# A change to a kernel

A Trainium2 kernel in raw Bass. Each change is traced through the code before it is run; then its result is given, and at the end why.

## The inputs

From the reference program:

~~~python
kernel_name = 'mk_macaron_d1_jaxref_r8_4761d8'
_drawn_inputs = setup_inputs
def setup_inputs(seed: int=0):
    np.random.seed(seed)
    _w = jnp.asarray
    def _L0_attn_setup():
        import jax, jax.numpy as jnp
        import numpy as np
        B, S, D = (2, 256, 256)
        H = 16
        HD = D // H
        key = jax.random.key(seed)
        ks = jax.random.split(key, 6)
        s = 1.0 / np.sqrt(D)
        return {'inputs': jax.random.normal(ks[0], (B, S, D), dtype=jnp.float32), 'w_q': jax.random.normal(ks[1], (D, D), dtype=jnp.float32) * s, 'w_k': jax.random.normal(ks[2], (D, D), dtype=jnp.float32) * s, 'w_v': jax.random.normal(ks[3], (D, D), dtype=jnp.float32) * s, 'w_o': jax.random.normal(ks[4], (D, D), dtype=jnp.float32) * s, 'b_o': jax.random.normal(ks[5], (D,), dtype=jnp.float32) * 0.02}
    _L0_attn_in = _L0_attn_setup()
    def _L0_ffn_setup():
        import jax, jax.numpy as jnp
        import numpy as np
        NUM_EXPERTS = 8
        TOP_K = 2
        key = jax.random.key(seed)
        ks = jax.random.split(key, 5)
        B, L, D, H = (2, 256, 256, 512)
        return {'layer_input': jax.random.normal(ks[0], (B, L, D), jnp.float32), 'router_weight': jax.random.normal(ks[1], (NUM_EXPERTS, D), jnp.float32) * 0.02, 'w_in': jax.random.normal(ks[2], (NUM_EXPERTS, 2 * H, D), jnp.float32) * 0.02, 'w_out': jax.random.normal(ks[3], (NUM_EXPERTS, D, H), jnp.float32) * 0.02, 'bias': jax.random.normal(ks[4], (D,), jnp.float32) * 0.02}
    _L0_ffn_in = _L0_ffn_setup()
    _d = {'L0_attn_inputs': _L0_attn_in['inputs'], 'L0_attn_w_q': _L0_attn_in['w_q'], 'L0_attn_w_k': _L0_attn_in['w_k'], 'L0_attn_w_v': _L0_attn_in['w_v'], 'L0_attn_w_o': _L0_attn_in['w_o'], 'L0_attn_b_o': _L0_attn_in['b_o'], 'L0_ffn_router_weight': _L0_ffn_in['router_weight'], 'L0_ffn_w_in': _L0_ffn_in['w_in'], 'L0_ffn_w_out': _L0_ffn_in['w_out'], 'L0_ffn_bias': _L0_ffn_in['bias']}
    _x0 = _d['L0_attn_inputs']
    _d['L0_attn_inputs'] = jax.random.normal(jax.random.fold_in(jax.random.key(seed), 1), (4, 256, 256), dtype=_x0.dtype)
    del _x0
    return _d
def setup_inputs(seed=0):
    import zlib
    import numpy as np
    out = dict(_drawn_inputs(seed))
    spreads = {}
    factors = {'L0_attn_b_o': 2.732,
     'L0_ffn_router_weight': 3.912,
     'L0_ffn_w_in': 3.387,
     'L0_ffn_w_out': 3.394}
    for name, (base, spread) in spreads.items():
        noise = np.random.default_rng([zlib.crc32(name.encode()), seed]).standard_normal(out[name].shape)
        drawn = base * np.exp(spread * noise) if base else spread * noise
        out[name] = jnp.asarray(drawn.astype(out[name].dtype))
    for name, factor in factors.items():
        out[name] = (out[name] * factor).astype(out[name].dtype)
    return out
~~~

## The kernel

This version passes the check below. Parts that the changes do not touch are left out, as marked.

~~~python
# ... lines 1 to 4 stand in the diff
ACT = mybir.ActivationFunctionType
F32 = mybir.dt.float32
# ... lines 7 to 12 stand in the diff
T = BATCH * SEQ
TILES = T // P
DK = D // P
E, TOPK, H = 8, 2, 512
HK = H // P
HEADS, HD = 16, 16
HPC = P // HD
VW = HD + 1
BLOCKS = (TOPK * T + E * (P - 1)) // P
EVEN, ODD = (BLOCKS + 1) // 2, BLOCKS // 2
PAIRS = TOPK * TILES
NEG = -1.0e30
AHEAD = 4
# ... lines 26 to 31 stand in the diff
        def sb(name, shape, dt=F32):
            return ctx.enter_context(nc.sbuf_tensor(name, shape, dt))
        def sem(name):
            return ctx.enter_context(nc.semaphore(name))
# ... lines 36 to 44 stand in the diff
        ident = sb("ident", [P, P])
        ident_b = sb("ident_b", [P, P], BF16)
        neg_mask = sb("neg_mask", [P, P], BF16)
        before = sb("before", [P, P], F16)
        ones = sb("ones", [P, P], F16)
        col = sb("col", [P, P])
        rev = sb("rev", [P, E])
        block_edge = sb("block_edge", [P, E])
        expert_before = sb("expert_before", [P, E, E])
        block_no = sb("block_no", [P, BLOCKS])
        pair_id = sb("pair_id", [P, PAIRS])
        trash_id = sb("trash_id", [P, BLOCKS])
# ... lines 57 to 64 stand in the diff
        rstd = sb("rstd", [P, TILES])
        logits = sb("logits", [P, TILES, E])
        logits2 = sb("logits2", [P, TILES, E])
        top = sb("top", [P, TOPK, TILES])
        hit = sb("hit", [P, TILES, E])
        first = sb("first", [P, TILES])
# ... lines 71 to 75 left out
        gate = sb("gate", [P, TOPK, TILES])
        over_edge = sb("over_edge", [P, E, E])
        n_blocks = sb("n_blocks", [P, E])
        first_block = sb("first_block", [P, E])
        end_block = sb("end_block", [P, E])
        place = sb("place", [P, TILES, E])
        placed = sb("placed", [P, TOPK, TILES, E])
        slot = sb("slot", [P, PAIRS])
# ... lines 84 to 92 stand in the diff
        scatter_row = sb("scatter_row", [P, BLOCKS], I32)
        gather_row = sb("gather_row", [P, BLOCKS], I32)
# ... lines 95 to 128 stand in the diff
        xnT_in_psum = sem("xnT_in_psum")
        xnT_ready = sem("xnT_ready")
        bias_added = sem("bias_added")
        x_added = sem("x_added")
# ... lines 133 to 137 left out
        ranks_done = sem("ranks_done")
        hot_ready = sem("hot_ready")
        pairs_done = sem("pairs_done")
# ... lines 141 to 147 stand in the diff
        g_done = sem("g_done")
        gT_in_psum = sem("gT_in_psum")
        gT_ready = sem("gT_ready")
# ... lines 151 to 156 stand in the diff
        k_done = sem("k_done")
        q_ready = sem("q_ready")
        k_ready = sem("k_ready")
# ... lines 160 to 171 left out
        o_done = sem("o_done")
        attn_added = sem("attn_added")
        block = ctx.enter_context(nc.Block())
        def after_first(f, j, n):
            return f or not isinstance(j, int) or j >= n
        def bc(ap, axis, shape):
            return ap.unsqueeze(axis).to_broadcast(shape)
        x_rows = x_in.rearrange("b (j p) d -> p (b j) d", p=P)
        out_rows = out.rearrange("b (j p) d -> p (b j) d", p=P)
        xn_rows = xn_dram.rearrange("(i p) d -> p i d", p=P)
# ... lines 182 to 210 stand in the diff
            def then(ins):
                steps[0] += 1
                ins.then_inc(const_step, 1)
                pool.wait_ge(const_step, steps[0])
            def iota(t, pattern, base, mult):
# ... lines 216 to 231 left out
            iota(pair_id[:, :].rearrange("p (k i) -> p k i", k=TOPK), [[T, TOPK], [P, TILES]], 1, 1)
            iota(trash_id[:, :], [[P, BLOCKS]], TOPK * T + 1, 1)
            then(pool.memset(neg_mask[:, :], 0.0))
            select(neg_mask[:, :], [[-1, P]], 0, 1, ALU.is_ge, NEG)
            then(pool.tensor_copy(ident_b[:, :], ident[:, :]))
# ... lines 237 to 248 stand in the diff
                    .then_inc(bias_added, 1)
            def gather(f, j):
                if f or j >= 2:
                    pool.wait_ge(xT_in_psum, f * BLOCKS + max(j - 1, 0))
                pool.indirect_dma_start(out=xb[j % 2][:, :], out_offset=None, in_=xn_dram,
                                        in_offset=bass.IndirectOffsetOnAxis(ap=gather_row[:, j:j + 1], axis=0))\
                    .then_inc(gathered[j % 2], 16)
            def scatter(f, j):
                pool.wait_ge(y_copied, f * BLOCKS + j + 1)
                pool.indirect_dma_start(out=y_dram, in_=y[j % 2][:, :], in_offset=None,
                                        out_offset=bass.IndirectOffsetOnAxis(ap=scatter_row[:, j:j + 1], axis=0))\
# ... lines 260 to 279 stand in the diff
                    if h >= 4:
                        pool.wait_ge(scores_done, b * HEADS + (h - 3))
                    pool.tensor_tensor(k_head[h % 4][:, :], kT[:, h // HPC, :],
                                       head_mask[:, h % HPC:h % HPC + 1].to_broadcast([P, SEQ]), ALU.mult).then_inc(k_head_ready, 1)
            ffn(1)
        @block.scalar
        def _(act):
            def turn_out(phase):
                for pair in range(TILES // 2):
                    act.wait_ge(xnT_in_psum, 4 * phase + pair + 1)
# ... lines 290 to 315 stand in the diff
                copy_xT(f, 1, 1)
# ... lines 317 to 322 stand in the diff
                for j in range(PEELED):
                    body(j, j % 2, j // 2)
                with act.Fori(0, LOOPED) as i:
                    for u in range(2):
                        body(i * 2 + (PEELED + u), (PEELED + u) % 2, i + (PEELED + u) // 2)
                for j in range(AFTER, BLOCKS):
# ... lines 329 to 335 stand in the diff
                    .then_inc(v_ready, 1)
            with act.Fori(0, BATCH) as b:
                act.wait_ge(q_done, b + 1)
                act.activation(qT[:, :, :], bank[7][:, :].rearrange("p (k t) -> p k t", k=DK), ACT.Copy,
                               scale=1.0 / SEQ ** 0.5).then_inc(q_ready, 1)
                for t in range(HEADS + 2):
                    if t < HEADS:
                        act.wait_ge(max_done, b * HEADS + (t + 1))
                        if t >= 3:
                            act.wait_ge(probsT_done, b * HEADS + (t - 2))
# ... lines 346 to 349 left out
                    if t >= 2 and t % 2:
                        h = t - 2
                        act.wait_ge(probsT_done, b * HEADS + (h + 1))
                        if h >= 2:
                            act.wait_ge(pv_done, b * HEADS + (h - 1))
                        act.activation(probsT[1][:, :, :], bank[4][:, 0:3 * P].rearrange("p (k t) -> p k t", k=3),
                                       ACT.Copy).then_inc(probsT_odd, 1)
# ... lines 357 to 361 left out
        def _(dve):
            steps = [0]
            def then(ins):
# ... lines 365 to 390 stand in the diff
                    then(dve.tensor_reduce(top[:, k, :], values[:, :, :], AX_X, ALU.max))
                    then(dve.tensor_tensor(hit[:, :, :], values[:, :, :], bc(top[:, k, :], 2, te), ALU.is_equal))
                    then(dve.tensor_tensor(hit[:, :, :], hit[:, :, :], bc(rev[:, :], 1, te), ALU.mult))
                    then(dve.tensor_reduce(first[:, :], hit[:, :, :], AX_X, ALU.max))
                    then(dve.tensor_tensor(choice[:, k, :, :], bc(rev[:, :], 1, te), bc(first[:, :], 2, te), ALU.is_equal))
                    if k == 0:
                        then(dve.scalar_tensor_tensor(logits2[:, :, :], choice[:, 0, :, :], -3.0e38, logits[:, :, :],
# ... lines 398 to 403 stand in the diff
                then(dve.tensor_reduce(n_blocks[:, :], over_edge[:, :, :], AX_X, ALU.add))
                then(dve.tensor_tensor(over_edge[:, :, :], expert_before[:, :, :], bc(n_blocks[:, :], 1, [P, E, E]), ALU.mult))
                then(dve.tensor_reduce(first_block[:, :], over_edge[:, :, :], AX_X, ALU.add))
                then(dve.tensor_tensor(end_block[:, :], first_block[:, :], n_blocks[:, :], ALU.add))
# ... lines 408 to 416 left out
                then(dve.tensor_tensor(blk_hot[:, :, :], bc(blk_i[:, :], 2, [P, PAIRS, BLOCKS]),
                                       bc(block_no[:, :], 1, [P, PAIRS, BLOCKS]), ALU.is_equal))
                then(dve.tensor_tensor(blk_pair[:, :, :], blk_hot[:, :, :], bc(pair_id[:, :], 2, [P, PAIRS, BLOCKS]), ALU.mult))
                dve.tensor_tensor(row_hot[:, :, :], bc(row_i[:, :], 2, [P, PAIRS, P]), bc(col[:, :], 1, [P, PAIRS, P]),
                                  ALU.is_equal).then_inc(hot_ready, 1)
                then(dve.tensor_tensor(past[:, :, :], bc(end_block[:, :], 1, [P, BLOCKS, E]),
# ... lines 423 to 428 stand in the diff
                then(dve.scalar_tensor_tensor(scatter_row[:, :], pair_of[:, :], 1.0, empty[:, :], ALU.subtract, ALU.add))
# ... lines 430 to 477 stand in the diff
                dve.tensor_copy(kT[:, :, :], bank[3][:, :].rearrange("p (k t) -> p k t", k=DK)).then_inc(k_ready, 1)
                for t in range(HEADS + 2):
                    if t < HEADS:
                        dve.wait_ge(scores_done, b * HEADS + (t + 1))
                        if t >= 4:
                            dve.wait_ge(probs_ready, b * HEADS + (t - 3))
# ... lines 484 to 486 left out
                    if t >= 2 and t % 2 == 0:
                        h = t - 2
                        dve.wait_ge(probsT_done, b * HEADS + (h + 1))
                        if h >= 2:
                            dve.wait_ge(pv_done, b * HEADS + (h - 1))
                        dve.tensor_copy(probsT[0][:, :, :], bank[3][:, 0:3 * P].rearrange("p (k t) -> p k t", k=3))\
                            .then_inc(probsT_even, 1)
                dve.wait_ge(pv_done, b * HEADS + HEADS)
                for qt in range(2):
                    cv = bank[5 + qt][:, 0:HEADS * VW].rearrange("p (h w) -> p h w", w=VW)
                    ins = dve.reciprocal(inv_sum[:, qt, :], cv[:, :, HD])
                ins.then_inc(inv_ready, 1)
                dve.wait_ge(inv_ready, b + 1)
                for qt in range(2):
                    cv = bank[5 + qt][:, 0:HEADS * VW].rearrange("p (h w) -> p h w", w=VW)
                    ins = dve.tensor_tensor(ctxv[:, qt, :, :], cv[:, :, 0:HD], bc(inv_sum[:, qt, :], 2, [P, HEADS, HD]),
                                            ALU.mult)
                ins.then_inc(ctx_ready, 1)
                dve.wait_ge(o_done, b + 1)
                rows = x[:, bass.ds(b * 2, 2), :]
# ... lines 507 to 513 stand in the diff
                for pair in range(TILES // 2):
                    pe.wait_ge(xn_ready, TILES * phase + 2 * pair + 2)
                    if pair >= 2:
                        pe.wait_ge(xnT_ready, 4 * phase + pair - 1)
                    for k in range(DK):
                        for i in range(2):
                            at = k * 256 + i * P
                            last = pe.transpose(bank[pair % 2][:, at:at + P], xn[:, 2 * pair + i, k * P:(k + 1) * P],
                                                ident[:, :])
                    last.then_inc(xnT_in_psum, 1)
            def route(f):
                for i in range(TILES):
                    if i % 2 == 0:
                        pe.wait_ge(xnT_ready, 8 * f + i // 2 + 1)
                    for k in range(DK):
                        last = pe.matmul(bank[7][:, i * E:(i + 1) * E], xnT[:, k, i * P:(i + 1) * P], wr[:, k, :],
                                         start=(k == 0), stop=(k == DK - 1))
                last.then_inc(logits_done, 1)
# ... lines 532 to 538 left out
                for i in range(TILES):
                    last = pe.matmul(bank[6][:, 0:E], ones[:, :], chosen[:, i, :], start=(i == 0), stop=(i == TILES - 1))
                last.then_inc(ranks_done, 1)
                pe.wait_ge(hot_ready, f + 1)
                for q in range(PAIRS):
                    last = pe.matmul(bank[7][:, 0:BLOCKS], row_hot[:, q, :], blk_pair[:, q, :], start=(q == 0),
                                     stop=(q == PAIRS - 1))
                last.then_inc(pairs_done, 1)
# ... lines 547 to 553 stand in the diff
            def expert(j):
                return pe.value_load(block_expert[0:1, bass.ds(j, 1)], min_val=0, max_val=E - 1)
# ... lines 556 to 578 stand in the diff
                pe.wait_ge(gT_ready, f * BLOCKS + j + 1)
                if after_first(f, j, 1):
                    pe.wait_ge(y_copied, f * BLOCKS + j)
                for c in range(HK):
                    last = pe.matmul(bank[6][:, 0:D], gT[:, c, :], w_out[:, bass.ds(e, 1), c, :], start=(c == 0),
                                     stop=(c == HK - 1))
                last.then_inc(y_done, 1)
            def ffn(f):
                turn(2 * f)
                if f == 0:
# ... lines 589 to 600 stand in the diff
                    turn_gated(f, j, u)
                    if project_next:
                        project(f, j + 1, 1 - u, 1)
                    if turn_next:
                        turn_block(f, j + 2, u, of_parity + (base[u] + 2))
                    combine(f, j)
                for j in range(PEELED):
                    body(j, j % 2, j // 2)
                with pe.Fori(0, LOOPED) as i:
                    for u in range(2):
# ... lines 611 to 618 stand in the diff
            pe.wait_ge(xnT_ready, 8)
            for t in range(TILES):
                if t >= 3:
                    pe.wait_ge(v_ready, t - 2)
                for k in range(DK):
                    last = pe.matmul(bank[t % 3][:, 0:D], xnT[:, k, t * P:(t + 1) * P], wv[:, k, :], start=(k == 0),
# ... lines 625 to 630 stand in the diff
                        for k in range(DK):
                            last = pe.matmul(to[:, c * SEQ:(c + 1) * SEQ], w[:, k, c * P:(c + 1) * P],
                                             xnT[:, k, bass.ds(b * SEQ, SEQ)], start=(k == 0), stop=(k == DK - 1))
                    last.then_inc(signal, 1)
                pe.wait_ge(q_ready, b + 1)
                for t in range(HEADS + 3):
                    if t < HEADS:
                        c = t // HPC
                        s = bank[t % 3]
                        pe.wait_ge(k_head_ready, b * HEADS + (t + 1))
                        if t >= 3:
                            pe.wait_ge(probs_ready, b * HEADS + (t - 2))
# ... lines 643 to 647 left out
                    if 2 <= t < HEADS + 2:
                        h = t - 2
                        pe.wait_ge(probs_ready, b * HEADS + (h + 1))
                        if h < 2:
                            pe.wait_ge(k_ready, b + 1)
                        if h >= 2:
                            pe.wait_ge(probsT_odd if h % 2 else probsT_even, b * (HEADS // 2) + h // 2)
                        for i in range(3):
                            last = pe.transpose(bank[3 + h % 2][:, i * P:(i + 1) * P], probs[h % 3][:, i, :], ident[:, :])
                        last.then_inc(probsT_done, 1)
                    if t >= 3:
                        h = t - 3
                        pr = probsT[h % 2]
                        if h % 2:
                            pe.wait_ge(probsT_odd, b * (HEADS // 2) + h // 2 + 1)
                        else:
                            pe.wait_ge(probsT_even, b * (HEADS // 2) + h // 2 + 1)
                        at = slice(h * VW, (h + 1) * VW)
# ... lines 666 to 668 left out
                        pe.matmul(bank[6][:, at], pr[:, 2, :], v1, start=False, stop=True).then_inc(pv_done, 1)
                pe.wait_ge(ctx_ready, b + 1)
                for c in range(DK):
                    for qt in range(2):
                        heads = ctxv[:, qt, c * HPC:(c + 1) * HPC, :].rearrange("p h d -> p (h d)")
                        last = pe.transpose(bank[7][:, c * SEQ + qt * P:c * SEQ + (qt + 1) * P], heads, ident[:, :])
                last.then_inc(ctxT_done, 1)
                pe.wait_ge(ctxT_ready, b + 1)
                for qt in range(2):
                    for c in range(DK):
                        last = pe.matmul(bank[5][:, qt * D:(qt + 1) * D], ctxT[:, c, qt * P:(qt + 1) * P], wo[:, c, :],
                                         start=(c == 0), stop=(c == DK - 1))
# ... lines 681 to 687 stand in the diff
        a = np.asarray(inputs[name])
        return np.ascontiguousarray(np.swapaxes(a, -1, -2) if turned else a)
# ... lines 690 to 702 left out
    ins = [nc.dram_tensor(f"in_{n}", a.shape, F32, kind="ExternalInput").ap() for n, a in arrays.items()]
# ... lines 704 to 706 left out
~~~

## The check

Each version is built for the chip and then run in the instruction-level simulator with its race detector on. The run must end, and the outputs must be finite and agree with the reference within bounds. A version can fail by a data race, a semaphore race, a deadlock, NaN or inf, wrong values, a read of memory that it has not written, or a refusal by the build. The simulator fills memory that was never written with NaN and refuses most reads of bytes that still belong to an earlier tile.

## Change 1, to the kernel above

~~~diff
--- before.py
+++ after.py
@@ -1,4 +1,5 @@
 from contextlib import ExitStack
+import numpy as np
 import concourse.bass as bass
 from concourse import mybir
 ALU = mybir.AluOpType
@@ -7,6 +8,7 @@
 F16 = mybir.dt.float16
 BF16 = mybir.dt.bfloat16
 I32 = mybir.dt.int32
+F32R = mybir.dt.float32r
 AX_X = mybir.AxisListType.X
 P = 128
 BATCH, SEQ, D = 4, 256, 256
@@ -26,6 +28,9 @@
 PEELED = 3
 LOOPED = (BLOCKS - 2 - PEELED) // 2
 AFTER = PEELED + 2 * LOOPED
+STAGES = 3
+CONSTS = 20
+TPAIRS = TILES // 2
 EPS = 1e-5
 def build(nc, x_in, wq_in, wk_in, wv_in, wo_in, bo_in, wr_in, win_in, wout_in, bias_in, out):
     with ExitStack() as ctx:
@@ -36,9 +41,56 @@
         bank = [ctx.enter_context(nc.psum_tensor(f"bank{i}", [P, 512], F32)) for i in range(8)]
         xn_dram = nc.dram_tensor("xn_scratch", (T, D), F32, kind="Internal").ap()
         y_dram = nc.dram_tensor("y_scratch", (TOPK * T + BLOCKS * P, D), F32, kind="Internal").ap()
-        w_in = sb("w_in", [P, E, DK, 2 * H])
+        w_hi = sb("w_hi", [P, E, DK, 2 * H], F32R)
+        w_lo = sb("w_lo", [P, E, DK, 2 * H], F32R)
         w_out = sb("w_out", [P, E, HK, D])
-        wq, wk, wv, wo = (sb(n, [P, DK, D]) for n in ("wq", "wk", "wv", "wo"))
+        xT_hi = [sb(f"xT_hi{u}", [P, DK, P], F32R) for u in range(2)]
+        xT_lo = [sb(f"xT_lo{u}", [P, DK, P], F32R) for u in range(2)]
+        arena = sb("arena", [P, 2560 + TOPK * TILES * D])
+        def view(base, at, shape, dt=F32, names="abc"):
+            words = int(np.prod(shape)) * (1 if dt in (F32, I32) else 2) // (1 if dt in (F32, I32) else 4)
+            v = base[:, at:at + words]
+            if dt != F32:
+                v = v.bitcast(dt)
+            if len(shape) > 1:
+                dims = names[:len(shape)]
+                v = v.rearrange(f"p ({' '.join(dims)}) -> p {' '.join(dims)}", **dict(zip(dims[1:], shape[1:])))
+            return v, at + words
+        w_out_words = w_out[:, :, :, :].rearrange("p e c d -> p (e c d)")
+        free_experts = E - 2 * STAGES
+        stage = [view(w_out_words, (free_experts + 2 * i) * HK * D, [DK, 2 * H])[0] for i in range(STAGES)]
+        xn, at = view(arena, 0, [TILES, D])
+        xnT, at = view(arena, at, [DK, T])
+        row_hot, at_hot = view(arena, at, [PAIRS, P], F16)
+        blk_hot, at_hot = view(arena, at_hot, [PAIRS, BLOCKS])
+        blk_pair, at_hot = view(arena, at_hot, [PAIRS, BLOCKS], F16)
+        qT, at = view(arena, at, [DK, SEQ])
+        kT, at = view(arena, at, [DK, SEQ])
+        k_head = [None] * 4
+        for i in range(4):
+            k_head[i], at = view(arena, at, [SEQ])
+        attn_w = [None] * 4
+        at = 0
+        for i in range(4):
+            attn_w[i], at = view(w_out_words, at, [DK, D])
+        wq, wk, wv, wo = attn_w
+        v, at = view(w_out_words, at, [TILES, HEADS, VW])
+        probs, probsT = [None] * 3, [None] * 2
+        for i in range(3):
+            probs[i], at = view(w_out_words, at, [3, P])
+        for i in range(2):
+            probsT[i], at = view(w_out_words, at, [3, P])
+        ctxv, at = view(w_out_words, at, [2, HEADS, HD])
+        ctxT, at = view(w_out_words, at, [DK, SEQ])
+        xb, y = [None] * 2, [None] * 2
+        at = 0
+        for i in range(2):
+            xb[i], at = view(arena, at, [D])
+            y[i], at = view(arena, at, [D])
+        sa, at = view(arena, at, [H])
+        g, at = view(arena, at, [H])
+        gT, at = view(arena, at, [HK, P])
+        y_in, at = view(arena, at, [TOPK, TILES, D])
         wr = sb("wr", [P, DK, E])
         bias_half = sb("bias_half", [P, D])
         bo = sb("bo", [P, D])
@@ -57,8 +109,6 @@
         head_mask = sb("head_mask", [P, HPC])
         minus_half = sb("minus_half", [P, TILES])
         x = sb("x", [P, TILES, D])
-        xn = sb("xn", [P, TILES, D])
-        xnT = sb("xnT", [P, DK, T])
         stats = sb("stats", [P, TILES, 6])
         mv = sb("mv", [P, TILES, 2])
         var_eps = sb("var_eps", [P, TILES])
@@ -84,9 +134,6 @@
         slot_i = sb("slot_i", [P, PAIRS], I32)
         row_i = sb("row_i", [P, PAIRS], I32)
         blk_i = sb("blk_i", [P, PAIRS], I32)
-        row_hot = sb("row_hot", [P, PAIRS, P], F16)
-        blk_hot = sb("blk_hot", [P, PAIRS, BLOCKS])
-        blk_pair = sb("blk_pair", [P, PAIRS, BLOCKS], F16)
         pair_of = sb("pair_of", [P, BLOCKS])
         empty = sb("empty", [P, BLOCKS])
         wrap = sb("wrap", [P, BLOCKS])
@@ -95,34 +142,20 @@
         past = sb("past", [P, BLOCKS, E])
         block_expert_f = sb("block_expert_f", [P, BLOCKS])
         block_expert = sb("block_expert", [P, BLOCKS], I32)
-        xb = [sb(f"xb{u}", [P, D]) for u in range(2)]
-        xT = [sb(f"xT{u}", [P, DK, P]) for u in range(2)]
-        sa = [sb(f"sa{u}", [P, H]) for u in range(2)]
-        g = [sb(f"g{u}", [P, H]) for u in range(2)]
-        gT = sb("gT", [P, HK, P])
-        y = [sb(f"y{u}", [P, D]) for u in range(2)]
-        y_in = sb("y_in", [P, TOPK, TILES, D])
-        qT = sb("qT", [P, DK, SEQ])
-        kT = sb("kT", [P, DK, SEQ])
-        k_head = [sb(f"k_head{u}", [P, SEQ]) for u in range(4)]
-        v = sb("v", [P, TILES, HEADS, VW])
         neg_max = [sb(f"neg_max{u}", [P, 2]) for u in range(4)]
-        probs = [sb(f"probs{u}", [P, 3, P]) for u in range(3)]
-        probsT = [sb(f"probsT{u}", [P, 3, P]) for u in range(2)]
         inv_sum = sb("inv_sum", [P, 2, HEADS])
-        ctxv = sb("ctxv", [P, 2, HEADS, HD])
-        ctxT = sb("ctxT", [P, DK, SEQ])
-        x_loaded = [sem(f"x_loaded{i}") for i in range(2)]
+        x_loaded = [sem(f"x_loaded{i}") for i in range(TPAIRS)]
         small_loaded = sem("small_loaded")
         attn_w_loaded = sem("attn_w_loaded")
-        win_loaded = sem("win_loaded")
+        stage_loaded = [sem(f"stage_loaded{i}") for i in range(STAGES)]
+        w_hi_ready = sem("w_hi_ready")
+        w_lo_front = sem("w_lo_front")
+        w_lo_back = sem("w_lo_back")
+        wout_loaded = sem("wout_loaded")
         xn_stored = sem("xn_stored")
-        y_loaded = sem("y_loaded")
+        y_loaded = [sem(f"y_loaded{i}") for i in range(TPAIRS)]
         out_stored = sem("out_stored")
         const_step = sem("const_step")
-        const_ready = sem("const_ready")
-        stats_done = sem("stats_done")
-        mv_done = sem("mv_done")
         var_ready = sem("var_ready")
         rstd_ready = sem("rstd_ready")
         xn_ready = sem("xn_ready")
@@ -141,7 +174,8 @@
         plan_ready = sem("plan_ready")
         gathered = [sem(f"gathered{u}") for u in range(2)]
         xT_in_psum = sem("xT_in_psum")
-        xT_ready = sem("xT_ready")
+        xT_hi_ready = sem("xT_hi_ready")
+        xT_lo_ready = sem("xT_lo_ready")
         a_done = sem("a_done")
         b_done = sem("b_done")
         silu_done = sem("silu_done")
@@ -151,6 +185,7 @@
         y_done = sem("y_done")
         y_copied = sem("y_copied")
         scattered = [sem(f"scattered{u}") for u in range(2)]
+        ones_ready = sem("ones_ready")
         v_done = sem("v_done")
         v_ready = sem("v_ready")
         q_done = sem("q_done")
@@ -182,29 +217,48 @@
         y_rows = y_dram[0:TOPK * T, :].rearrange("(k i p) d -> p k i d", p=P, k=TOPK)
         @block.sync
         def _(sp):
-            for half in range(2):
-                rows = slice(half * TILES // 2, (half + 1) * TILES // 2)
-                sp.dma_start(x[:, rows, :], x_rows[:, rows, :]).then_inc(x_loaded[half], 16)
+            for i in range(TPAIRS):
+                rows = slice(2 * i, 2 * i + 2)
+                sp.dma_start(x[:, rows, :], x_rows[:, rows, :]).then_inc(x_loaded[i], 16)
             sp.dma_start(wr[:, :, :], wr_in.rearrange("(k p) e -> p k e", p=P)).then_inc(small_loaded, 16)
             sp.dma_start(bias_half[:, :], bias_in.partition_broadcast(P)).then_inc(small_loaded, 16)
             sp.dma_start(bo[:, :], bo_in.partition_broadcast(P)).then_inc(small_loaded, 16)
+            def load_w_out(first, last):
+                sp.dma_start(w_out[:, first:last, :, :],
+                             wout_in[first:last].rearrange("e (k p) n -> p (e k) n", p=P)).then_inc(wout_loaded, 16)
+            def split(e):
+                sp.wait_ge(w_hi_ready, e + 1)
+                sp.wait_ge(w_lo_front, e + 1)
+                sp.wait_ge(w_lo_back, e + 1)
             for e in range(E):
-                sp.dma_start(w_in[:, e, :, :], win_in[e].rearrange("(k p) n -> p k n", p=P)).then_inc(win_loaded, 16)
-                sp.dma_start(w_out[:, e, :, :], wout_in[e].rearrange("(k p) n -> p k n", p=P)).then_inc(win_loaded, 16)
-            for dst, src in ((wq, wq_in), (wk, wk_in), (wv, wv_in), (wo, wo_in)):
-                sp.dma_start(dst[:, :, :], src.rearrange("(k p) n -> p k n", p=P)).then_inc(attn_w_loaded, 16)
+                if e >= STAGES:
+                    split(e - STAGES)
+                sp.dma_start(stage[e % STAGES][:, :, :], win_in[e].rearrange("(k p) n -> p k n", p=P))\
+                    .then_inc(stage_loaded[e % STAGES], 16)
+            load_w_out(0, free_experts)
+            for e in range(E - STAGES, E):
+                split(e)
+                at = free_experts + 2 * (e % STAGES)
+                load_w_out(at, at + 2)
             for f in range(2):
-                sp.wait_ge(xn_ready, TILES * (2 * f + 1))
-                sp.dma_start(xn_rows, xn[:, :, :]).then_inc(xn_stored, 16)
+                if f == 0:
+                    sp.wait_ge(y_done, BLOCKS)
+                    for dst, src in ((wq, wq_in), (wk, wk_in), (wv, wv_in), (wo, wo_in)):
+                        sp.dma_start(dst[:, :, :], src.rearrange("(k p) n -> p k n", p=P)).then_inc(attn_w_loaded, 16)
+                else:
+                    sp.wait_ge(o_done, BATCH)
+                    for e in range(0, E, 2):
+                        load_w_out(e, e + 2)
                 sp.wait_ge(scattered[0], 16 * EVEN * (f + 1))
                 sp.wait_ge(scattered[1], 16 * ODD * (f + 1))
-                for i in range(0, TILES, 2):
+                for i in range(TPAIRS):
                     for k in range(TOPK):
-                        sp.dma_start(y_in[:, k, i:i + 2, :], y_rows[:, k, i:i + 2, :]).then_inc(y_loaded, 16)
+                        sp.dma_start(y_in[:, k, 2 * i:2 * i + 2, :], y_rows[:, k, 2 * i:2 * i + 2, :])\
+                            .then_inc(y_loaded[i], 16)
             for i in range(0, TILES, 2):
                 sp.wait_ge(x_added, TILES + i + 2)
                 sp.dma_start(out_rows[:, i:i + 2, :], x[:, i:i + 2, :]).then_inc(out_stored, 16)
-            sp.wait_ge(out_stored, 16 * TILES // 2)
+            sp.wait_ge(out_stored, 16 * TPAIRS)
         @block.gpsimd
         def _(pool):
             steps = [0]
@@ -237,12 +291,18 @@
             then(pool.memset(head_mask[:, :], 1.0))
             select(head_mask[:, :], [[-HD, HPC]], 0, 1, ALU.is_ge, 0.0)
             select(head_mask[:, :], [[HD, HPC]], HD - 1, -1, ALU.is_ge, 0.0)
-            pool.memset(v[:, :, :, HD:VW], 1.0).then_inc(const_ready, 1)
+            assert steps[0] == CONSTS
             pool.wait_ge(small_loaded, 48)
             then(pool.tensor_scalar(bias_half[:, :], bias_half[:, :], 0.5, None, ALU.mult))
             def inverse_root(phase):
-                pool.wait_ge(var_ready, phase + 1)
-                pool.tensor_tensor(rstd[:, :], var_eps[:, :], minus_half[:, :], ALU.pow).then_inc(rstd_ready, 1)
+                for i in range(TPAIRS):
+                    pool.wait_ge(var_ready, TPAIRS * phase + i + 1)
+                    two = slice(2 * i, 2 * i + 2)
+                    pool.tensor_tensor(rstd[:, two], var_eps[:, two], minus_half[:, two], ALU.pow).then_inc(rstd_ready, 1)
+            def split_back(e):
+                pool.wait_ge(w_hi_ready, e + 1)
+                pool.tensor_tensor(w_lo[:, e, 1, :], stage[e % STAGES][:, 1, :], w_hi[:, e, 1, :].bitcast(F32),
+                                   ALU.subtract).then_inc(w_lo_back, 1)
             def add_bias(phase, b):
                 pool.wait_ge(xn_ready, TILES * (phase + 1))
                 pool.tensor_tensor(x[:, :, :], x[:, :, :], bc(b[:, :], 1, [P, TILES, D]), ALU.add)\
@@ -260,20 +320,27 @@
                     .then_inc(scattered[j % 2], 16)
             def ffn(f):
                 inverse_root(2 * f)
-                add_bias(2 * f, bias_half)
+                if f == 0:
+                    for e in range(E):
+                        split_back(e)
                 pool.wait_ge(plan_ready, f + 1)
                 pool.wait_ge(xn_stored, 16 * (f + 1))
                 if f:
-                    pool.wait_ge(y_loaded, 16 * TILES * f)
+                    for i in range(TPAIRS):
+                        pool.wait_ge(y_loaded[i], 16 * TOPK)
                 for j in range(AHEAD):
                     gather(f, j)
                 for j in range(BLOCKS):
                     if j + AHEAD < BLOCKS:
                         gather(f, j + AHEAD)
                     scatter(f, j)
+                    if j == 2:
+                        add_bias(2 * f, bias_half)
             ffn(0)
             inverse_root(1)
             add_bias(1, bo)
+            pool.wait_ge(attn_w_loaded, 64)
+            pool.memset(v[:, :, :, HD:VW], 1.0).then_inc(ones_ready, 1)
             with pool.Fori(0, BATCH) as b:
                 pool.wait_ge(k_ready, b + 1)
                 for h in range(HEADS):
@@ -290,26 +357,45 @@
                     act.activation(xnT[:, :, pair * 256:(pair + 1) * 256],
                                    bank[pair % 2][:, :].rearrange("p (k t) -> p k t", k=DK), ACT.Copy)\
                         .then_inc(xnT_ready, 1)
+            def split_front(e):
+                act.wait_ge(stage_loaded[e % STAGES], 16 * (e // STAGES + 1))
+                act.activation(w_hi[:, e, :, :], stage[e % STAGES][:, :, :], ACT.Copy).then_inc(w_hi_ready, 1)
             def copy_xT(f, j, u):
                 act.wait_ge(xT_in_psum, f * BLOCKS + j + 1)
                 if after_first(f, j, 2):
                     act.wait_ge(b_done, f * BLOCKS + j - 1)
-                act.activation(xT[u][:, :, :], bank[5][:, 0:D].rearrange("p (k t) -> p k t", k=DK), ACT.Copy)\
-                    .then_inc(xT_ready, 1)
+                act.activation(xT_hi[u][:, :, :], bank[5][:, 0:D].rearrange("p (k t) -> p k t", k=DK), ACT.Copy)\
+                    .then_inc(xT_hi_ready, 1)
             def silu(f, j, u):
                 act.wait_ge(a_done, f * BLOCKS + j + 1)
-                if after_first(f, j, 2):
-                    act.wait_ge(g_done, f * BLOCKS + j - 1)
-                act.activation(sa[u][:, :], bank[u][:, :], ACT.Silu).then_inc(silu_done, 1)
+                if after_first(f, j, 1):
+                    act.wait_ge(g_done, f * BLOCKS + j)
+                act.activation(sa[:, :], bank[u][:, :], ACT.Silu).then_inc(silu_done, 1)
+            def copy_gT(f, j):
+                act.wait_ge(gT_in_psum, f * BLOCKS + j + 1)
+                if after_first(f, j, 1):
+                    act.wait_ge(y_done, f * BLOCKS + j)
+                act.activation(gT[:, :, :], bank[4][:, :].rearrange("p (c t) -> p c t", c=HK), ACT.Copy)\
+                    .then_inc(gT_ready, 1)
             def copy_y(f, j, u, scatters_before):
                 act.wait_ge(y_done, f * BLOCKS + j + 1)
                 if not isinstance(scatters_before, int) or scatters_before:
                     act.wait_ge(scattered[u], scatters_before * 16)
                 act.activation(y[u][:, :], bank[6][:, 0:D], ACT.Copy).then_inc(y_copied, 1)
             def ffn(f):
+                if f == 0:
+                    split_front(0)
                 turn_out(2 * f)
+                act.wait_ge(xn_ready, TILES * (2 * f + 1))
+                act.dma_start(xn_rows, xn[:, :, :]).then_inc(xn_stored, 16)
+                if f == 0:
+                    for e in range(1, E - 2):
+                        split_front(e)
                 act.wait_ge(gap_ready, f + 1)
                 act.activation(e1[:, :], gap[:, :], ACT.Exp).then_inc(e1_ready, 1)
+                if f == 0:
+                    for e in range(E - 2, E):
+                        split_front(e)
                 base = (EVEN * f, ODD * f)
                 copy_xT(f, 0, 0)
                 silu(f, 0, 0)
@@ -317,6 +403,7 @@
                 def body(j, u, of_parity, silu_next=True, copy_next=True):
                     if silu_next:
                         silu(f, j + 1, 1 - u)
+                    copy_gT(f, j)
                     if copy_next:
                         copy_xT(f, j + 2, u)
                     copy_y(f, j, u, of_parity + base[u])
@@ -329,7 +416,6 @@
                     body(j, j % 2, j // 2, j + 1 < BLOCKS, j + 2 < BLOCKS)
             ffn(0)
             turn_out(1)
-            act.wait_ge(const_ready, 1)
             for t in range(TILES):
                 act.wait_ge(v_done, t + 1)
                 act.activation(v[:, t, :, 0:HD], bank[t % 3][:, 0:D].rearrange("p (h d) -> p h d", h=HEADS), ACT.Copy)\
@@ -365,26 +451,40 @@
                 steps[0] += 1
                 ins.then_inc(route_step, 1)
                 dve.wait_ge(route_step, steps[0])
-            def normalise(phase):
-                for i in range(TILES):
-                    if phase == 0 and i % (TILES // 2) == 0:
-                        dve.wait_ge(x_loaded[i // (TILES // 2)], 16)
-                    last = dve.bn_stats(stats[:, i, :], x[:, i, :])
-                last.then_inc(stats_done, 1)
-                dve.wait_ge(stats_done, phase + 1)
-                for i in range(TILES):
-                    last = dve.bn_aggr(mv[:, i, :], stats[:, i, :])
-                last.then_inc(mv_done, 1)
-                dve.wait_ge(mv_done, phase + 1)
-                dve.tensor_scalar(var_eps[:, :], mv[:, :, 1], EPS, None, ALU.add).then_inc(var_ready, 1)
-                dve.wait_ge(rstd_ready, phase + 1)
-                if phase:
-                    dve.wait_ge(xnT_in_psum, 4 * phase)
-                for i in range(TILES):
-                    dve.tensor_scalar(xn[:, i, :], x[:, i, :], mv[:, i, 0:1], rstd[:, i:i + 1], ALU.subtract, ALU.mult)\
+            def measure(phase, i):
+                two = slice(2 * i, 2 * i + 2)
+                if phase == 0:
+                    dve.wait_ge(x_loaded[i], 16)
+                dve.bn_stats(stats[:, 2 * i, :], x[:, 2 * i, :])
+                then(dve.bn_stats(stats[:, 2 * i + 1, :], x[:, 2 * i + 1, :]))
+                dve.bn_aggr(mv[:, 2 * i, :], stats[:, 2 * i, :])
+                then(dve.bn_aggr(mv[:, 2 * i + 1, :], stats[:, 2 * i + 1, :]))
+                dve.tensor_scalar(var_eps[:, two], mv[:, two, 1], EPS, None, ALU.add).then_inc(var_ready, 1)
+            def scale(phase, i):
+                dve.wait_ge(rstd_ready, TPAIRS * phase + i + 1)
+                for t in (2 * i, 2 * i + 1):
+                    dve.tensor_scalar(xn[:, t, :], x[:, t, :], mv[:, t, 0:1], rstd[:, t:t + 1], ALU.subtract, ALU.mult)\
                         .then_inc(xn_ready, 1)
+            def normalise(phase, before=None):
+                for i in range(TPAIRS + 1):
+                    if i < TPAIRS:
+                        if before:
+                            before(i)
+                        measure(phase, i)
+                    if i >= 1 and phase != 1:
+                        scale(phase, i - 1)
+                if phase == 1:
+                    for i in range(TPAIRS):
+                        scale(phase, i)
+            def split_low(e):
+                dve.wait_ge(w_hi_ready, e + 1)
+                dve.tensor_tensor(w_lo[:, e, 0, :], stage[e % STAGES][:, 0, :], w_hi[:, e, 0, :].bitcast(F32),
+                                  ALU.subtract).then_inc(w_lo_front, 1)
             def route(f):
                 te = [P, TILES, E]
+                if f == 0:
+                    split_low(0)
+                    split_low(1)
                 dve.wait_ge(logits_done, f + 1)
                 then(dve.tensor_copy(logits[:, :, :], bank[7][:, 0:TILES * E].rearrange("p (i e) -> p i e", e=E)))
                 for k, values in enumerate((logits, logits2)):
@@ -398,6 +498,9 @@
                                                       ALU.mult, ALU.add))
                 dve.tensor_tensor(chosen[:, :, :], choice[:, 0, :, :], choice[:, 1, :, :], ALU.add).then_inc(chosen_ready, 1)
                 dve.tensor_tensor(gap[:, :], top[:, 1, :], top[:, 0, :], ALU.subtract).then_inc(gap_ready, 1)
+                if f == 0:
+                    split_low(2)
+                    split_low(3)
                 dve.wait_ge(ranks_done, f + 1)
                 then(dve.tensor_tensor(over_edge[:, :, :], bc(bank[6][:, 0:E], 2, [P, E, E]),
                                        bc(block_edge[:, :], 1, [P, E, E]), ALU.is_gt))
@@ -423,6 +526,9 @@
                                        bc(block_no[:, :], 2, [P, BLOCKS, E]), ALU.is_le))
                 then(dve.tensor_reduce(block_expert_f[:, :], past[:, :, :], AX_X, ALU.add))
                 then(dve.tensor_scalar(block_expert[:, :], block_expert_f[:, :], float(E - 1), None, ALU.min))
+                if f == 0:
+                    split_low(4)
+                    split_low(5)
                 dve.wait_ge(pairs_done, f + 1)
                 then(dve.tensor_copy(pair_of[:, :], bank[7][:, 0:BLOCKS]))
                 then(dve.scalar_tensor_tensor(empty[:, :], pair_of[:, :], 0.0, trash_id[:, :], ALU.is_equal, ALU.mult))
@@ -430,48 +536,58 @@
                 then(dve.tensor_scalar(wrap[:, :], pair_of[:, :], T + 0.5, -float(T), ALU.is_gt, ALU.mult))
                 then(dve.scalar_tensor_tensor(wrap[:, :], pair_of[:, :], 1.0, wrap[:, :], ALU.subtract, ALU.add))
                 dve.tensor_scalar(gather_row[:, :], wrap[:, :], 0.0, None, ALU.max).then_inc(plan_ready, 1)
+                if f == 0:
+                    split_low(6)
+                    split_low(7)
                 dve.wait_ge(e1_ready, f + 1)
                 then(dve.tensor_scalar(den[:, :], e1[:, :], 1.0, None, ALU.add))
                 then(dve.reciprocal(den[:, :], den[:, :]))
                 then(dve.tensor_scalar(gate[:, 0, :], den[:, :], 0.5, None, ALU.mult))
                 then(dve.tensor_tensor(gate[:, 1, :], gate[:, 0, :], e1[:, :], ALU.mult))
+            def copy_xT_low(f, j, u):
+                dve.wait_ge(xT_hi_ready, f * BLOCKS + j + 1)
+                if after_first(f, j, 2):
+                    dve.wait_ge(b_done, f * BLOCKS + j - 1)
+                dve.tensor_tensor(xT_lo[u][:, :, :], bank[5][:, 0:D].rearrange("p (k t) -> p k t", k=DK),
+                                  xT_hi[u][:, :, :].bitcast(F32), ALU.subtract).then_inc(xT_lo_ready, 1)
             def gated(f, j, u):
                 dve.wait_ge(b_done, f * BLOCKS + j + 1)
                 dve.wait_ge(silu_done, f * BLOCKS + j + 1)
-                if after_first(f, j, 2):
-                    dve.wait_ge(gT_in_psum, f * BLOCKS + j - 1)
-                dve.tensor_tensor(g[u][:, :], sa[u][:, :], bank[2 + u][:, :], ALU.mult).then_inc(g_done, 1)
-            def copy_gT(f, j):
-                dve.wait_ge(gT_in_psum, f * BLOCKS + j + 1)
                 if after_first(f, j, 1):
-                    dve.wait_ge(y_done, f * BLOCKS + j)
-                dve.tensor_copy(gT[:, :, :], bank[4][:, :].rearrange("p (c t) -> p c t", c=HK)).then_inc(gT_ready, 1)
+                    dve.wait_ge(gT_in_psum, f * BLOCKS + j)
+                dve.tensor_tensor(g[:, :], sa[:, :], bank[2 + u][:, :], ALU.mult).then_inc(g_done, 1)
+            def add_rows(f, i):
+                dve.wait_ge(y_loaded[i], 16 * TOPK * (f + 1))
+                for k in range(TOPK):
+                    for t in (2 * i, 2 * i + 1):
+                        ins = dve.scalar_tensor_tensor(x[:, t, :], y_in[:, k, t, :], gate[:, k, t:t + 1], x[:, t, :],
+                                                       ALU.mult, ALU.add)
+                        if k == TOPK - 1:
+                            ins.then_inc(x_added, 1)
+                    if k == 0:
+                        then(ins)
+                dve.wait_ge(x_added, TILES * f + 2 * i + 2)
             def ffn(f):
-                normalise(2 * f)
                 route(f)
+                copy_xT_low(f, 0, 0)
+                copy_xT_low(f, 1, 1)
                 gated(f, 0, 0)
+                def body(j, u, gate_next=True, copy_next=True):
+                    if copy_next:
+                        copy_xT_low(f, j + 2, u)
+                    if gate_next:
+                        gated(f, j + 1, 1 - u)
                 for j in range(PEELED):
-                    copy_gT(f, j)
-                    gated(f, j + 1, 1 - j % 2)
+                    body(j, j % 2)
                 with dve.Fori(0, LOOPED) as i:
-                    for u in range(PEELED, PEELED + 2):
-                        copy_gT(f, i * 2 + u)
-                        gated(f, i * 2 + (u + 1), 1 - u % 2)
+                    for u in range(2):
+                        body(i * 2 + (PEELED + u), (PEELED + u) % 2)
                 for j in range(AFTER, BLOCKS):
-                    copy_gT(f, j)
-                    if j + 1 < BLOCKS:
-                        gated(f, j + 1, 1 - j % 2)
+                    body(j, j % 2, j + 1 < BLOCKS, j + 2 < BLOCKS)
                 dve.wait_ge(bias_added, 2 * f + 1)
-                dve.wait_ge(y_loaded, 16 * TILES * (f + 1))
-                for i in range(TILES):
-                    then(dve.scalar_tensor_tensor(x[:, i, :], y_in[:, 0, i, :], gate[:, 0, i:i + 1], x[:, i, :],
-                                                  ALU.mult, ALU.add))
-                    ins = dve.scalar_tensor_tensor(x[:, i, :], y_in[:, 1, i, :], gate[:, 1, i:i + 1], x[:, i, :],
-                                                   ALU.mult, ALU.add)
-                    ins.then_inc(x_added, 1)
-                dve.wait_ge(x_added, TILES * (f + 1))
+            normalise(0)
             ffn(0)
-            normalise(1)
+            normalise(1, before=lambda i: add_rows(0, i))
             dve.wait_ge(bias_added, 2)
             with dve.Fori(0, BATCH) as b:
                 dve.wait_ge(k_done, b + 1)
@@ -507,7 +623,10 @@
                 dve.tensor_tensor(rows, rows, bank[5][:, :].rearrange("p (q d) -> p q d", q=2), ALU.add)\
                     .then_inc(attn_added, 1)
             dve.wait_ge(attn_added, BATCH)
+            normalise(2)
             ffn(1)
+            for i in range(TPAIRS):
+                add_rows(1, i)
         @block.tensor
         def _(pe):
             def turn(phase):
@@ -547,7 +666,7 @@
             def turn_block(f, j, u, gathers):
                 pe.wait_ge(gathered[u], gathers * 16)
                 if after_first(f, j, 1):
-                    pe.wait_ge(xT_ready, f * BLOCKS + j)
+                    pe.wait_ge(xT_lo_ready, f * BLOCKS + j)
                 for k in range(DK):
                     last = pe.transpose(bank[5][:, k * P:(k + 1) * P], xb[u][:, k * P:(k + 1) * P], ident[:, :])
                 last.then_inc(xT_in_psum, 1)
@@ -556,23 +675,26 @@
             def project(f, j, u, half):
                 e = expert(j)
                 if half == 0:
-                    pe.wait_ge(xT_ready, f * BLOCKS + j + 1)
+                    pe.wait_ge(xT_lo_ready, f * BLOCKS + j + 1)
+                    if f == 0:
+                        pe.wait_ge(w_lo_front, e + 1)
+                        pe.wait_ge(w_lo_back, e + 1)
                     if after_first(f, j, 2):
                         pe.wait_ge(silu_done, f * BLOCKS + j - 1)
-                else:
-                    if after_first(f, j, 2):
-                        pe.wait_ge(g_done, f * BLOCKS + j - 1)
-                for k in range(DK):
-                    last = pe.matmul(bank[2 * half + u][:, :], xT[u][:, k, :],
-                                     w_in[:, bass.ds(e, 1), k, half * H:(half + 1) * H],
-                                     start=(k == 0), stop=(k == DK - 1))
+                elif after_first(f, j, 2):
+                    pe.wait_ge(g_done, f * BLOCKS + j - 1)
+                parts = [(k, tok, wts) for tok, wts in ((xT_hi, w_hi), (xT_lo, w_hi), (xT_hi, w_lo)) for k in range(DK)]
+                for n, (k, tok, wts) in enumerate(parts):
+                    last = pe.matmul(bank[2 * half + u][:, :], tok[u][:, k, :],
+                                     wts[:, bass.ds(e, 1), k, half * H:(half + 1) * H],
+                                     start=(n == 0), stop=(n == len(parts) - 1))
                 last.then_inc(b_done if half else a_done, 1)
             def turn_gated(f, j, u):
                 pe.wait_ge(g_done, f * BLOCKS + j + 1)
                 if after_first(f, j, 1):
                     pe.wait_ge(gT_ready, f * BLOCKS + j)
                 for c in range(HK):
-                    last = pe.transpose(bank[4][:, c * P:(c + 1) * P], g[u][:, c * P:(c + 1) * P], ident[:, :])
+                    last = pe.transpose(bank[4][:, c * P:(c + 1) * P], g[:, c * P:(c + 1) * P], ident[:, :])
                 last.then_inc(gT_in_psum, 1)
             def combine(f, j):
                 e = expert(j)
@@ -589,12 +711,12 @@
                     pe.wait_ge(small_loaded, 48)
                 route(f)
                 pe.wait_ge(plan_ready, f + 1)
-                pe.wait_ge(win_loaded, 32 * E)
                 base = (EVEN * f, ODD * f)
                 turn_block(f, 0, 0, base[0] + 1)
                 project(f, 0, 0, 0)
                 project(f, 0, 0, 1)
                 turn_block(f, 1, 1, base[1] + 1)
+                pe.wait_ge(wout_loaded, 16 * (1 + STAGES) + 16 * f * E // 2)
                 def body(j, u, of_parity, project_next=True, turn_next=True):
                     if project_next:
                         project(f, j + 1, 1 - u, 0)
@@ -611,8 +733,7 @@
                         body(i * 2 + (PEELED + u), (PEELED + u) % 2, i + (PEELED + u) // 2)
                 for j in range(AFTER, BLOCKS):
                     body(j, j % 2, j // 2, j + 1 < BLOCKS, j + 2 < BLOCKS)
-            pe.wait_ge(const_step, 2)
-            pe.wait_ge(const_ready, 1)
+            pe.wait_ge(const_step, CONSTS)
             ffn(0)
             turn(1)
             pe.wait_ge(attn_w_loaded, 64)
@@ -625,6 +746,7 @@
                                      stop=(k == DK - 1))
                 last.then_inc(v_done, 1)
             pe.wait_ge(v_ready, TILES)
+            pe.wait_ge(ones_ready, 1)
             with pe.Fori(0, BATCH) as b:
                 for w, to, signal in ((wq, bank[7], q_done), (wk, bank[3], k_done)):
                     for c in range(DK):
@@ -681,7 +803,6 @@
                 last.then_inc(o_done, 1)
             ffn(1)
 def kernel(**inputs):
-    import numpy as np
     import concourse.bacc as bacc
     from concourse.bass_utils import run_bass_kernel_spmd
     def lay(name, turned=False):
~~~

### Trace

1. Hunks in order.
- Header: `numpy` at module level, F32R, `STAGES = 3`, `CONSTS = 20`, `TPAIRS` = 4.
- Buffers: `w_in` becomes `w_hi`/`w_lo` (F32R); `xT` becomes `xT_hi`/`xT_lo`; most work buffers become views of `arena` or `w_out`; `sa` and `g` become single.
- Semaphores: `stage_loaded`, `w_hi_ready`, `w_lo_front`/`w_lo_back`, `wout_loaded`, `y_loaded[i]`, `ones_ready`; `const_ready` goes.
- SP: pairwise loads, staged experts, late attention weights, reloaded `w_out`.
- Pool: paired roots, `split_back`, later `add_bias`, later memset of `v`.
- ACT: `split_front`, `xn` store, `copy_gT`.
- DVE: paired normalise, `split_low`, `copy_xT_low`, `add_rows`.
- PE: three-part projections, new waits.

2. Layout. TILES = 8, PAIRS = 16, BLOCKS = 3064 // 128 = 23. In arena words: `xn` 0-2048, `xnT` 2048-4096; `row_hot` 4096-5120 (2048 halves), `blk_hot` to 5488, `blk_pair` to 5672; over them `qT` 4096-4608, `kT` to 5120, `k_head` to 6144. The second use is `xb`/`y` 0-1024, `sa` to 1536, `g` to 2048, `gT` to 2560, `y_in` to 6656, exactly the arena. In `w_out`, of 8192 words: attention weights 0-2048, `v` to 4224, `probs` to 5376, `probsT` to 6144, `ctxv` to 6656, `ctxT` to 7168. Stages start at 2048, 4096, 6144 and hold 2048 each. Everything is in bounds.

3. Space, in bytes per partition. `w_hi` and `w_lo` 131072, `w_out` 32768, arena 26624: 190464. `xT` four times 1024: 194560. `x` 8192, two biases 2048, `wr` 64: 204864. The six square constants 2048: 206912. Small tables, taking the five left-out declarations as the gap, gate and choice arrays that later lines use, come to about 5.5 KB, for about 212450. The Trainium skill's SBUF page leaves about 208 KiB. It fits with about 400 bytes; padding of small tensors could eat some of that, so a little doubt stays.

4. Can expert staging stall? ACT runs `split_front(0)`, turns out, then experts 1 to 5. Expert 3 needs SP past `split(0)`, hence `split_low(0)`, which DVE runs before `logits_done`. Expert 5 needs `split_low(2)`, behind `logits_done`, whose `xnT` ACT has already turned out. Expert 6 needs low 3, expert 7 needs low 4; low 4 follows `ranks_done` and `hot_ready` work, which need no later ACT result. `gap_ready` comes before low 2. Pool does its eight back halves after the roots. The chain drains.

5. Stage overwritten early? For experts 5, 6, 7, SP waits all three readers, then loads at 6, 2, 4, the stage just freed. Experts 0 and 1 lie under no stage. `wout_loaded` totals 64 in the first pass and 128 in the second, as `16 * (1 + STAGES) + 16 * f * E // 2` gives. Each `stage_loaded` has one DMA in flight, and the shared counters are waited only at full totals. `load_w_out` pairs a `[P, 2, 4, 256]` destination with a `[P, 8, 256]` source: `e` strides four `k` steps, so the grouping is legal, and the element order agrees. Whether the builder insists on equal ranks is not printed.

6. Arena reuse in the first pass. Does a gather land in `xn` while it is read? `pool.wait_ge(xn_stored, 16 * (f + 1))` covers the store, and `plan_ready` follows `logits_done`, hence PE's transposes. `sa` and `g` follow gathered blocks. `gT` overwrites `xnT` after PE's route matmuls. `y_in` loads after all scatters, past the readers of `xnT` and `row_hot`.

7. Into attention. Phase 1 delays every `scale` until all four `add_rows`, so ACT cannot write `xnT` over unread `y_in`. The removed `dve.wait_ge(xnT_in_psum, 4 * phase)` is covered: `y_loaded` follows scatters, which follow every block's transposes. Attention weights wait `y_done` 23. Pool's ones wait `attn_w_loaded` 64, and PE waits `ones_ready`. ACT fills disjoint columns of `v`.

8. Back to the second pass. DVE has waited `o_done` and `attn_added` before `normalise(2)` and `route(1)`, so `qT`, `kT` and `k_head` are consumed. SP reloads `w_out` after `o_done` 4, when `probs`, `v` and `ctxT` are read.

9. Block pipeline. ACT: hi(0), silu(0), hi(1); DVE: low(0), low(1), gated(0); PE: turn 0, project 0, turn 1. In body 0 PE's project(1) needs `xT_lo_ready` 2, satisfied; turn_gated(0) needs `g_done` 1; combine(0) needs `gT_ready` 1, given by ACT after silu(1), which needs `a_done` 2 and `g_done` 1. Low(2) follows hi(2), which needs `b_done` 1. Block 12 repeats this with each index raised. At block 21 no turn or copy follows; block 22 only combines. Pool's gather 4 needs `xT_in_psum` 3, produced in body 0 before combine. No cycle.

10. PSUM bank 5: ACT reads, then DVE reads after `xT_hi_ready`, then PE writes after `xT_lo_ready`. Banks 0-3 wait `silu_done` and `g_done` two blocks back. In the block pipeline bank 4 is now read by ACT alone, guarded by `gT_ready`. The six matmuls set `start` only at n = 0 in one bank, so sums keep.

11. Single `sa` and `g`: silu(j) waits `g_done` j, so DVE has finished the old `sa`; gated(j) waits `gT_in_psum` j, so PE has finished the old `g`.

12. Same-engine DVE steps. `bn_aggr` follows a waited `bn_stats`; the pair's first instruction finishes first on the FIFO queue. In `add_rows` k = 0 is waited before k = 1, and `x_added` before `measure`. `mv` is waited before `var_eps`. `rstd` reaches DVE by `rstd_ready`, count `TPAIRS * phase + i + 1`, matching Pool.

13. Bias timing. `add_bias` for the FFN now runs at j == 2, after `xn_ready`; DVE waits `bias_added` 1, and 3 in the second pass. Phase 1's `bo` waits `xn_ready` 16, and DVE waits 2 before adding attention.

14. Operands. `xT_lo` takes one PSUM input on DVE; Pool touches only SBUF. hi+lo with three products drops only lo·lo, far below a plausible bound. `pe.wait_ge(w_lo_front, e + 1)` uses a loaded value; waits on loop expressions already occur, and `w_lo` implies `w_hi`. `CONSTS` is asserted against steps partly left out.

15. Forecast: no fault is found. The riskiest access is `xnT` written over `y_in`, closed by the phase-1 split of measuring and scaling. Residual risk lies in a build refusal, over space or the DMA ranks.

Verdict before the run: it passes the check (chance of passing: 75 in 100).

### Result

The version passed the check.

## Why change 1 passed

A near version deadlocked:

~~~text
DeadlockException: Deadlock detected!
simulate(): machine quiescent with 20 timeline(s) still parked — deadlock:
  core 0 I-1212: parked on SemWait { wait: SyncWait { sync_type: semaphore, id: 131, ant_name: Some("e1_ready"), wait_mode: sem_ge_imm, wait_value: Some(1), wait_reg: None }, receive_overhead_ns: 7 }
  core 0 I-1807: parked on SemWait { wait: SyncWait { sync_type: semaphore, id: 136, ant_name: Some("gathered0"), wait_mode: sem_ge_imm, wait_value: Some(16), wait_reg: None }, receive_overhead_ns: 29 }
[cut]
~~~

From that version to this one:

~~~diff
--- before.py
+++ after.py
@@ -390,8 +390,11 @@
                 act.dma_start(xn_rows, xn[:, :, :]).then_inc(xn_stored, 16)
                 if f == 0:
-                    for e in range(1, E):
+                    for e in range(1, E - 2):
                         split_front(e)
                 act.wait_ge(gap_ready, f + 1)
                 act.activation(e1[:, :], gap[:, :], ACT.Exp).then_inc(e1_ready, 1)
+                if f == 0:
+                    for e in range(E - 2, E):
+                        split_front(e)
                 base = (EVEN * f, ODD * f)
                 copy_xT(f, 0, 0)
@@ -498,4 +501,5 @@
                 if f == 0:
                     split_low(2)
+                    split_low(3)
                 dve.wait_ge(ranks_done, f + 1)
                 then(dve.tensor_tensor(over_edge[:, :, :], bc(bank[6][:, 0:E], 2, [P, E, E]),
@@ -524,5 +528,6 @@
                 then(dve.tensor_scalar(block_expert[:, :], block_expert_f[:, :], float(E - 1), None, ALU.min))
                 if f == 0:
-                    split_low(3)
+                    split_low(4)
+                    split_low(5)
                 dve.wait_ge(pairs_done, f + 1)
                 then(dve.tensor_copy(pair_of[:, :], bank[7][:, 0:BLOCKS]))
@@ -532,4 +537,7 @@
                 then(dve.scalar_tensor_tensor(wrap[:, :], pair_of[:, :], 1.0, wrap[:, :], ALU.subtract, ALU.add))
                 dve.tensor_scalar(gather_row[:, :], wrap[:, :], 0.0, None, ALU.max).then_inc(plan_ready, 1)
+                if f == 0:
+                    split_low(6)
+                    split_low(7)
                 dve.wait_ge(e1_ready, f + 1)
                 then(dve.tensor_scalar(den[:, :], e1[:, :], 1.0, None, ALU.add))
@@ -571,7 +579,4 @@
                         gated(f, j + 1, 1 - u)
                 for j in range(PEELED):
-                    if f == 0:
-                        for e in range(4 + 2 * j, min(6 + 2 * j, E)):
-                            split_low(e)
                     body(j, j % 2)
                 with dve.Fori(0, LOOPED) as i:
~~~

The expert staging loop between ACT, SP, DVE and Pool breaks most easily. Stages are reused modulo 3, so SP loads expert 7 only after `split(4)`, which needs `split_low(4)` on DVE.

In the near version ACT ran `split_front` for experts 1 to 7 before the Exp that raises `e1_ready`. DVE had run only lows 0 to 3 when it reached `dve.wait_ge(e1_ready, f + 1)`. The circle: `split_front(7)` waits for the load, the load for `split_low(4)`, DVE for `e1_ready`, ACT for `split_front(7)`. The message shows the `e1_ready` waiter at value 1. The `gathered0` waiter at 16 fits PE's first `turn_block`: Pool would be held in `split_back(7)` before any gather. The other 18 parked timelines are cut, so the full circle comes from the code.

Here `range(1, E - 2)` puts Exp before experts 6 and 7, and `split_low(4)` follows ranks and pair work that needs nothing further from ACT. Lows up to 7 precede the `e1_ready` wait. Moving Exp alone would not do: lows left in the block loop would sit behind `copy_xT_low`, which needs ACT past `split_front(7)` (not run). The deciding rule is the code's in-order waits per engine.

The trace in hindsight. The forecast was right. Step 4 decided it: expert 7 needs low 4, and low 4 follows `ranks_done` and `hot_ready` work, which need no later ACT result. It does not name the Exp or the `e1_ready` wait, around which the near version locked, but its chain covers them. Step 9's "block 22 only combines" is loose: `turn_gated(f, j, u)` is unconditional in PE's `body`, so block 22 also transposes its gated rows. Recounted: stages freed at 6, 2, 4; `wout_loaded` 64 then 128; arena 6656 words; gather 4 waits for 3. Step 3 estimated the small tables, including declarations in left-out lines, and step 14 rested on partly left-out constant steps. The pass settles the space doubt, the DMA rank doubt of step 5 and the `CONSTS` assertion for the build; it proves nothing about timing on a chip.

To carry over. When weight staging through a few reused buffers is interleaved with routing work, follow each reload back to the engine that frees the stage. Then check that no wait placed before that freeing step depends on an instruction queued behind the reload's consumer.
